# Expert tile loop of the gated cross-attention and mixture-of-experts kernel: ordering the reuse of the weighted-output ring against the accumulating scatter

A Trainium2 kernel in raw Bass, reviewed for correctness before it was run.

## The reference

~~~python
import numpy as np
import jax
import jax.numpy as jnp
def _softmax(x, axis=-1):
    return jax.nn.softmax(x, axis=axis)
def _gelu(x):
    return jax.nn.gelu(x, approximate=True)
def _silu(x):
    return jax.nn.silu(x)
def _sigmoid(x):
    return jax.nn.sigmoid(x)
def _layernorm(x, axis=-1, eps=1e-05):
    m = jnp.mean(x, axis=axis, keepdims=True)
    v = jnp.var(x, axis=axis, keepdims=True)
    return (x - m) / jnp.sqrt(v + eps)
def _scatter_add(tgt, idx, src, axis=0):
    return tgt.at[idx].add(src)
def _segment_sum(src, seg, n):
    return jax.ops.segment_sum(src, seg, n)
kernel_name = 'mk_flamingo_gated_d1_seqx_r4_29505f'
def setup_inputs(seed: int=0):
    np.random.seed(seed)
    _w = jnp.asarray
    def _rec_inputs():
        import jax
        import jax.numpy as jnp
        _rk = jax.random.key(seed)
        x = 7.22e-05 + 1 * jax.random.normal(jax.random.fold_in(_rk, 1), (8, 256, 512), jnp.float32)
        _lenS = 256 - jax.random.randint(jax.random.fold_in(_rk, 7), (8,), 0, max(1, 256 // 4) + 1, jnp.int32)
        _lenS2 = 256 - jax.random.randint(jax.random.fold_in(_rk, 8), (8,), 0, max(1, 256 // 4) + 1, jnp.int32)
        _ctx_2048P = jax.random.normal(jax.random.fold_in(_rk, 11), (8, 16, 512), jnp.float32)
        _ctx_2048c = jax.random.dirichlet(jax.random.fold_in(_rk, 511), 0.3 * jnp.ones((16,), jnp.float32), (8, 256))
        _ctx_2048t = jnp.einsum('bsk,bkd->bsd', _ctx_2048c, _ctx_2048P)
        _ctx_2048t = _ctx_2048t * jax.lax.rsqrt(jnp.mean(jnp.square(_ctx_2048t)) + 1e-12) * 0.953939
        ctx_2048 = 4.13588e-05 + 0.999923 * (_ctx_2048t + 0.3 * jax.random.normal(jax.random.fold_in(_rk, 611), (8, 256, 512), jnp.float32))
        _g = jax.random.normal(jax.random.fold_in(_rk, 9001), (2, 1), jnp.float32)
        _g = jnp.sign(_g) * jnp.maximum(jnp.abs(_g), 1.0) + (_g == 0) * 1.0
        g_xattn = _g[0]
        g_ffn = _g[1]
        return (x, ctx_2048, g_xattn, g_ffn)
    x, ctx_2048, g_xattn, g_ffn = _rec_inputs()
    def _L0_xattn_setup():
        import jax, jax.numpy as jnp
        import numpy as np
        N_HEADS = 16
        K_CH = 256 // N_HEADS
        SCALE = 1.0 / np.sqrt(K_CH)
        key = jax.random.key(seed)
        ks = jax.random.split(key, 10)
        B, C, T = (4, 256, 512)
        Cout = 256
        xavier = lambda k, o, i: jax.random.uniform(k, (o, i), jnp.float32, -1.0, 1.0) * np.sqrt(6.0 / (o + i))
        return {'x': jax.random.normal(ks[0], (B, C, T), jnp.float32), 'c': jax.random.normal(ks[1], (B, C, T), jnp.float32), 'Wq': xavier(ks[2], C, C), 'bq': jnp.zeros((C,), jnp.float32), 'Wk': xavier(ks[3], C, C), 'bk': jnp.zeros((C,), jnp.float32), 'Wv': xavier(ks[4], C, C), 'bv': jnp.zeros((C,), jnp.float32), 'Wo': xavier(ks[5], Cout, C), 'bo': jnp.zeros((Cout,), jnp.float32)}
    _L0_xattn_all = _L0_xattn_setup()
    _L0_xattn_in = {k: v for k, v in _L0_xattn_all.items() if k in ('Wq', 'bq', 'Wk', 'bk', 'Wv', 'bv', 'Wo', 'bo')}
    del _L0_xattn_all
    def _L0_ffn_setup():
        import jax, jax.numpy as jnp
        import numpy as np
        NUM_EXPERTS = 12
        TOP_K = 2
        FFN_DIM = 320
        HIDDEN = 512
        key = jax.random.key(seed)
        k0, k1, k2, k3, k4 = jax.random.split(key, 5)
        B, S, H, F, E = (4, 256, HIDDEN, FFN_DIM, NUM_EXPERTS)
        hidden_states = jax.random.normal(k0, (B, S, H), dtype=jnp.float32)
        gate_w = jax.random.normal(k1, (E, H), dtype=jnp.float32) * 0.02
        w1 = jax.random.normal(k2, (E, F, H), dtype=jnp.float32) * 0.02
        w2 = jax.random.normal(k3, (E, H, F), dtype=jnp.float32) * 0.02
        w3 = jax.random.normal(k4, (E, F, H), dtype=jnp.float32) * 0.02
        return {'hidden_states': hidden_states, 'gate_w': gate_w, 'w1': w1, 'w2': w2, 'w3': w3}
    _L0_ffn_all = _L0_ffn_setup()
    _L0_ffn_in = {k: v for k, v in _L0_ffn_all.items() if k in ('gate_w', 'w1', 'w2', 'w3')}
    del _L0_ffn_all
    return {'x': x, 'ctx_2048': ctx_2048, 'g_xattn': g_xattn, 'g_ffn': g_ffn, 'L0_xattn_Wq': _L0_xattn_in['Wq'], 'L0_xattn_bq': _L0_xattn_in['bq'], 'L0_xattn_Wk': _L0_xattn_in['Wk'], 'L0_xattn_bk': _L0_xattn_in['bk'], 'L0_xattn_Wv': _L0_xattn_in['Wv'], 'L0_xattn_bv': _L0_xattn_in['bv'], 'L0_xattn_Wo': _L0_xattn_in['Wo'], 'L0_xattn_bo': _L0_xattn_in['bo'], 'L0_ffn_gate_w': _L0_ffn_in['gate_w'], 'L0_ffn_w1': _L0_ffn_in['w1'], 'L0_ffn_w2': _L0_ffn_in['w2'], 'L0_ffn_w3': _L0_ffn_in['w3']}
def reference(x, ctx_2048, g_xattn, g_ffn, L0_xattn_Wq, L0_xattn_bq, L0_xattn_Wk, L0_xattn_bk, L0_xattn_Wv, L0_xattn_bv, L0_xattn_Wo, L0_xattn_bo, L0_ffn_gate_w, L0_ffn_w1, L0_ffn_w2, L0_ffn_w3):
    import jax
    import jax.numpy as jnp
    def _L0_xattn_ref(x, c, Wq, bq, Wk, bk, Wv, bv, Wo, bo):
        import jax, jax.numpy as jnp
        import numpy as np
        N_HEADS = 16
        K_CH = 256 // N_HEADS
        SCALE = 1.0 / np.sqrt(K_CH)
        B, C, T = x.shape
        H, K = (N_HEADS, K_CH)
        q = jnp.einsum('oc,bct->bot', Wq, x) + bq[None, :, None]
        k = jnp.einsum('oc,bct->bot', Wk, c) + bk[None, :, None]
        v = jnp.einsum('oc,bct->bot', Wv, c) + bv[None, :, None]
        q = q.reshape(B, H, K, T)
        k = k.reshape(B, H, K, -1)
        v = v.reshape(B, H, K, -1)
        scores = jnp.einsum('bhkt,bhks->bhts', q, k) * SCALE
        p = jax.nn.softmax(scores, axis=-1)
        out = jnp.einsum('bhts,bhks->bhkt', p, v)
        out = out.reshape(B, H * K, T)
        return jnp.einsum('oc,bct->bot', Wo, out) + bo[None, :, None]
    def _L0_ffn_ref(hidden_states, gate_w, w1, w2, w3):
        import jax, jax.numpy as jnp
        import numpy as np
        NUM_EXPERTS = 12
        TOP_K = 2
        FFN_DIM = 320
        HIDDEN = 512
        B, S, H = hidden_states.shape
        x = hidden_states.reshape(-1, H)
        T = x.shape[0]
        logits = x @ gate_w.T
        probs = jax.nn.softmax(logits, axis=-1)
        top_w, top_i = jax.lax.top_k(probs, TOP_K)
        top_w = top_w / jnp.sum(top_w, axis=-1, keepdims=True)
        cw = jnp.zeros((T, NUM_EXPERTS), dtype=x.dtype)
        cw = cw.at[jnp.arange(T)[:, None], top_i].add(top_w)
        out = jnp.zeros_like(x)
        for e in range(NUM_EXPERTS):
            h = jax.nn.silu(x @ w1[e].T) * (x @ w3[e].T)
            out = out + h @ w2[e].T * cw[:, e:e + 1]
        return out.reshape(B, S, H)
    x = x + jnp.tanh(g_xattn[0]) * _L0_xattn_ref(_layernorm(x, axis=-1), ctx_2048, L0_xattn_Wq, L0_xattn_bq, L0_xattn_Wk, L0_xattn_bk, L0_xattn_Wv, L0_xattn_bv, L0_xattn_Wo, L0_xattn_bo)
    x = x + jnp.tanh(g_ffn[0]) * _L0_ffn_ref(_layernorm(x, axis=-1), L0_ffn_gate_w, L0_ffn_w1, L0_ffn_w2, L0_ffn_w3)
    return x
_drawn_inputs = setup_inputs
def setup_inputs(seed=0):
    import zlib
    import numpy as np
    out = dict(_drawn_inputs(seed))
    spreads = {'L0_xattn_bq': (0.0, 0.294),
     'L0_xattn_bk': (0.0, 0.8),
     'L0_xattn_bv': (0.0, 0.1),
     'L0_xattn_bo': (0.0, 0.1)}
    factors = {}
    for name, (base, spread) in spreads.items():
        noise = np.random.default_rng([zlib.crc32(name.encode()), seed]).standard_normal(out[name].shape)
        drawn = base * np.exp(spread * noise) if base else spread * noise
        out[name] = jnp.asarray(drawn.astype(out[name].dtype))
    for name, factor in factors.items():
        out[name] = (out[name] * factor).astype(out[name].dtype)
    return out
~~~

## The kernel before

This version failed with a data race:

~~~text
RaceCondition: Single-core race (core 0)
WRITE(yo2) without proper synchronization with prior op READ(yo2) that updates s_add to 48, but this WRITE only waited on s_add >= 32. The prior op is SDMA packets on SWDGE queue 0 (qPoolDynamic) engines 0,1,2,3,4,5,6,7,8,9,10,11,12,13,14,15 (#11 on engine 0).
Prior Instruction I-1191 :  PL DMACopy out=[dt.float32@out_set:[[512, 2176], [1, 512]]] in=[dt.float32@yo2_set:[[512, 128], [1, 512]], dt.uint32@slot_out_set+2:[[43, 128], [1, 1]], R[Pool_last_index_1189]] queue=qPoolDynamic mode=Copy oob_is_err=True cce_op=AluOpType.add single_packet=False ant_dge_precooked=False  update:S[s_add]+=16
Current Instruction I-2983 : ACT Activation out=[dt.float32@yo2_set:[[512, 128], [1, 512]]] in=[dt.float32@O0_set:[[512, 128], [1, 512]], 0, dt.float32@slot_w_set:R[Activation_tmp_2981][[43, 128], [1, 1]], 0] func=ActivationFunctionType.Copy  update:S[s_yo]++1
~~~

Parts that the change does not touch are left out, as marked.

~~~python
from contextlib import ExitStack
import concourse.bass as bass
from concourse import mybir
ALU = mybir.AluOpType
ACT = mybir.ActivationFunctionType
AX_X = mybir.AxisListType.X
F32 = mybir.dt.float32
F16 = mybir.dt.float16
I32 = mybir.dt.int32
U32 = mybir.dt.uint32
U16 = mybir.dt.uint16
P = 128
EPS = 1e-5
class At:
    def __init__(self, i, mul, add):
        self.i, self.mul, self.add = i, mul, add
    def value(self, k=1, c=0):
        if self.i is None:
            return k * self.add + c
        return self.i * (k * self.mul) + (k * self.add + c)
    def before(self, n):
        return At(self.i, self.mul, self.add - n)
# ... lines 23 to 66 left out
def flamingo_kernel(nc, x, ctx_in, g_xattn, g_ffn, WqT, bq, WkT, bk, WvT, bv, WoT, bo, gateT, wall, out):
    B, C, T = x.shape
    H, DK = 16, C // 16
    CT, TT = C // P, T // P
    NE = gateT.shape[1]
    WCOL = wall.shape[2]
    FT = 3
    F = (WCOL - FT * T) // (2 * TT)
    assert -(-F // P) == FT
    FL = F - (FT - 1) * P
    TOP = 2
    TOK = B * C
    NT = TOK // P
    TILES = (TOP * TOK + NE * (P - 1)) // P
    SCALE = DK ** -0.5
    ZW = H * T // P
    G = H // 2
    SHIFT = 64.0
    PARTS = 3
    GROUPS, GH = H // 4, 4
    RING = 4
    UM = H * TT // 2
    Z_LEAST, Z_MOST = 1e-20, 1e30
    HOT = TOP * NT // 4
    LO = 2048.0
    TR = 4
    LAG = 2
    PIECES = 4
    EB = 4
    HB = 2 * (FT - 1) + 1
    assert 2 * FL == P
    W2 = TT * 2 * F
    WS, HS = 256.0, 16.0
    WQ = WCOL // 4
    q_dram = nc.dram_tensor("q_parts", [2, C, T], F16).ap()
    k_dram = nc.dram_tensor("k_parts", [2, C, T], F16).ap()
    z_dram = nc.dram_tensor("inverse_sums", [GH, GROUPS, T], F32).ap()
    shift_dram = nc.dram_tensor("shift_rows", [H, T], F16).ap()
    xn_dram = nc.dram_tensor("tokens_normed", [TOK, 2 * T], F16).ap()
    w_dram = nc.dram_tensor("weight_parts", [NE, P, 2, WCOL], F16).ap()
# ... lines 107 to 110 left out
    with top:
        def sb(name, shape, dt=F32, stack=top):
            return stack.enter_context(nc.sbuf_tensor(name, shape, dt))
        def sem(name):
            return top.enter_context(nc.semaphore(name))
# ... lines 116 to 141 left out
        Q = [sb(f"Q{i}", [P, G, T], F16, att) for i in range(2)]
        K = [sb(f"K{i}", [P, G, T], F16, att) for i in range(2)]
        V = [sb(f"V{i}", [P, TT, H, 2 * DK], F32, att) for i in range(2)]
# ... lines 145 to 175 left out
        W = sb("W", [P, EB * 2 * WCOL], F16)
# ... lines 177 to 215 left out
        table = sb("table", [P, TILES + NE], U16)
        xg = [sb(f"xg{i}", [P, 2 * T], F16) for i in range(TR)]
        xT = [sb(f"xT{i}", [P, 2 * TT, P], F16) for i in range(2)]
        act1 = [sb(f"act1_{i}", [P, F]) for i in range(2)]
        hh = [sb(f"hh{i}", [P, F]) for i in range(2)]
        hs = [sb(f"hs{i}", [P, 2 * F], F16) for i in range(2)]
        hT = [sb(f"hT{i}", [P, HB, P], F16) for i in range(2)]
        yo = [sb(f"yo{i}", [P, T]) for i in range(TR)]
        S = [top.enter_context(nc.psum_tensor(f"S{i}", [P, 2 * T], F32)) for i in range(2)]
        O = [top.enter_context(nc.psum_tensor(f"O{i}", [P, T], F32)) for i in range(2)]
        MA = top.enter_context(nc.psum_tensor("MA", [P, T], F32))
        MC = top.enter_context(nc.psum_tensor("MC", [P, T], F32))
        h1_ps, h3_ps = S[0][:, 0:F], S[0][:, T:T + F]
        xt_ps, ht_ps = S[1][:, 0:T].bitcast(F16), S[1][:, T:2 * T].bitcast(F16)
        y_ps = O[0]
        bq_c, bk_c, bo_c = (cols[:, n * CT:(n + 1) * CT] for n in range(3))
        bog_c = cols[:, 3 * CT:4 * CT]
        tg_c = cols[:, 4 * CT:4 * CT + 2]
        tgs_c = cols[:, 4 * CT + 4:4 * CT + 5]
        bv_r = rows[:, 0:C]
        g_r = rows[:, 2 * C:2 * C + 2]
        fast = Signals(lambda name: sem("f_" + name))
        slow = Signals(lambda name: sem("g_" + name))
        s_okall = sem("s_okall")
        s_oksum = sem("s_oksum")
        s_bad = sem("s_bad")
        s_rows = [sem(f"s_rows{i}") for i in range(2)]
        s_done = sem("s_done")
        def both_runs(eng, attention):
            attention(eng, fast, False)
            eng.wait_ge(s_bad, 1)
            with eng.If(eng.value_load(bad[0:1, 0:1], min_val=0, max_val=1) > 0):
                attention(eng, slow, True)
        NCONST2 = 3 + 3 + 1
        s_rowc = sem("s_rowc")
        s_const = sem("s_const")
        s_const2 = sem("s_const2")
        s_pool_c = sem("s_pool_c")
        s_num = sem("s_num")
        s_best = sem("s_best")
        s_hot = sem("s_hot")
        s_tilw = sem("s_tilw")
        s_w4 = sem("s_w4")
        s_init = sem("s_init")
        s_bias = sem("s_bias")
        s_tanh = sem("s_tanh")
        s_bog = sem("s_bog")
        s_vone = sem("s_vone")
        A_USES = {n: k for k, n in enumerate(("k0", "k1", "q0", "q1", "v0", "v1"))}
        C_USES = {n: k for k, n in enumerate(("o0", "o1", "t0", "t1", "lg", "lt"))}
        NA, NCU = len(A_USES), len(C_USES)
        EXTRA = {3: "k0", 4: "k1", 5: "q0", 7: "q1", 8: "o0", 9: "v0", 10: "o1", 11: "v1", 12: "t0", 13: "t1",
                 14: "lg", 15: "lt"}
        ON_AT, XN2_AT, SPLIT_AT = 6, 11, 6
        OZ = 16 * 4 * GH
        VS = GROUPS * TT
        def quarters(t):
            if t.i is None and t.add == 0:
                steps, experts = (4, 8, 11, 12), (0,)
            elif t.i is None and t.add == 1:
                steps, experts = (0, 2, 4, 6, 8, 10, 12, 14), (1, 2)
            elif t.i is None and t.add == B:
                steps, experts = (0, 2, 4, 6, 8, 10, 12, 13), (NE - 3, NE - 2)
            elif t.i is None and t.add == B + 1:
                steps, experts = (7, 7), (NE - 1,)
            else:
                steps, experts = (0, 5, 9, 12), (t.before(-1),)
            experts = [e if isinstance(e, At) else At(None, 0, e) for e in experts]
            return [(v, experts[n // 4], n % 4) for n, v in enumerate(steps)]
        def slots(eng, slot):
            slot(eng, At(None, 0, 0), 0, True, False, False)
            slot(eng, At(None, 0, 1), 1, True, True, False)
            with eng.Fori(0, (B - 2) // 2) as i:
                slot(eng, At(i, 2, 2), 0, True, True, True)
                slot(eng, At(i, 2, 3), 1, True, True, True)
            slot(eng, At(None, 0, B), 0, False, True, True)
            slot(eng, At(None, 0, B + 1), 1, False, False, True)
        s_r = sem("s_r")
        s_wexp = sem("s_wexp")
        s_rank = sem("s_rank")
        s_tab = sem("s_tab")
        s_tok = sem("s_tok")
        s_table = sem("s_table")
        s_wr = sem("s_wr")
        s_wf = [sem(f"s_wf{i}") for i in range(2)]
        s_whi, s_wlo = sem("s_whi"), sem("s_wlo")
        s_wst = [sem(f"s_wst{i}") for i in range(2)]
        s_hi = sem("s_hi")
        s_lo = sem("s_lo")
        s_xg = [sem(f"s_xg{i}") for i in range(TR)]
        s_xt = sem("s_xt")
        s_xT = sem("s_xT")
        s_h1 = sem("s_h1")
        s_h = sem("s_h")
        s_silu = sem("s_silu")
        s_hh = sem("s_hh")
        s_ht = sem("s_ht")
        s_hT = sem("s_hT")
        s_y = sem("s_y")
        s_yo = sem("s_yo")
        def tiles(eng, step):
            first = TR - 1
            rounds = (TILES - first - 1) // TR
            for n in range(first):
                step(eng, At(None, 0, n), n)
            with eng.Fori(0, rounds) as i:
                for n in range(first, first + TR):
                    step(eng, At(i, TR, n), n)
            for n in range(first + rounds * TR, TILES):
                step(eng, At(None, 0, n), n)
        def load_expert(eng, e):
            flat = w_dram[e].rearrange("p h n -> p (h n)")
            step = 2 * WCOL // PIECES
            for n in range(PIECES):
                at = (e % EB) * 2 * WCOL + n * step
                eng.dma_start(W[:, at:at + step], flat[:, n * step:(n + 1) * step]).then_inc(s_wr, 16)
        s_add = sem("s_add")
        s_stored = sem("s_stored")
        s_spare = sem("s_spare")
        ranks, hots = [0], []
        block = top.enter_context(nc.Block())
        @block.sync
        def _(sp):
            sp.dma_start(w4[:, 0, :, :], WkT.rearrange("(k p) n -> p k n", p=P)).then_inc(s_const, 16)
            def attention(sp, g, guard):
                sp.sem_inc(g.oz, 16)
                sp.sem_inc(g.xnst, 16)
                def load_batch(b, par):
                    sp.dma_start(ctx_sb[par][:, :, :],
                                 c_v[bass.ds(b.value(), 1)].rearrange("b p m t -> p (b m) t")).then_inc(g.xc, 16)
                    sp.dma_start(res[:, bass.ds(b.value(CT * T), CT * T)].rearrange("p (m t) -> p m t", m=CT),
                                 x_v[bass.ds(b.value(), 1)].rearrange("b p m t -> p (b m) t")).then_inc(g.xc, 16)
                def slot(sp, t, par, a, b_, c):
                    if b_ and guard:
                        bb = t.before(1)
                        wait(sp, g.shld, bb, 32, 0, s_bog)
                        wait(sp, g.shift, bb, 1, 1, s_bog)
                        sp.dma_start(shift_dram.rearrange("h (n p) -> (h n) p", p=P), shift_t[:, :])\
                            .then_inc(g.shst, 16)
                        wait(sp, g.shst, bb, 16, 16, s_bog)
                        for s in range(2):
                            row = 64 * s + PARTS * DK
                            sp.dma_start(Q[1 - par][row:row + 1, :, :],
                                         shift_dram.rearrange("(a g s) t -> s a g t", s=2, a=1)[s]).then_inc(g.shld, 16)
                    if a:
                        wait(sp, g.xc, t, 32, 0, s_bog)
                        wait(sp, g.a_free, t, NA, -NA)
                        load_batch(t, par)
                    if c:
                        bc = t.before(2)
                        wait(sp, g.os, bc, GROUPS, GROUPS, s_bog)
                        wait(sp, g.on, bc, 1, 1)
                        sp.dma_start(zl[:, :], osum[par][DK::2 * DK, :, :]).then_inc(g.zl, 16)
                        for half in range(2):
                            for j in range(GH):
                                if (half, j) == (1, 0):
                                    wait(sp, g.rz, bc, 1, 1)
                                    sp.dma_start(z_dram.rearrange("j g t -> (j g t)").rearrange("(p n) -> p n", p=P),
                                                 zr[:, :]).then_inc(g.zst, 16)
                                dst0 = 64 * half + DK * j
                                src = osum[par][2 * DK * j:2 * DK * j + DK, half::2, :]
                                sp.dma_start(oc[dst0:dst0 + DK, :, :], src).then_inc(g.oz, 16)
                        wait(sp, g.zst, bc, 16, 16)
                        for half in range(2):
                            for j in range(GH):
                                dst0 = 64 * half + DK * j
                                src = z_dram[j:j + 1, half::2, :].to_broadcast([DK, CT, T])
                                sp.dma_start(zc[dst0:dst0 + DK, :, :], src).then_inc(g.oz, 16)
                    if a:
                        wait(sp, g.qk, t, 16 * 4 * PARTS, 0, s_bog)
                        wait(sp, g.kl, t, 1, 1)
                        sp.dma_start(k_dram.rearrange("h (m p) t -> p h m t", p=P), ks[:, :, :, :]).then_inc(g.qkst, 16)
                        wait(sp, g.ql, t, 1, 1)
                        sp.dma_start(q_dram.rearrange("h (m p) t -> p h m t", p=P), qs[:, :, :, :]).then_inc(g.qkst, 16)
                        wait(sp, g.qkst, t, 32, 32, s_bog)
                        wait(sp, g.full, t, 2 * VS, -2 * VS)
                        sp.wait_ge(s_rows[par], 4)
                        for s in range(2):
                            for r, (qp, kp) in enumerate(((0, 0), (1, 0), (0, 1))):
                                for stack, dram, part in ((Q, q_dram, qp), (K, k_dram, kp)):
                                    src = dram[part].rearrange("(g s c) t -> s c g t", s=2, c=DK)[s]
                                    sp.dma_start(stack[par][64 * s + DK * r:64 * s + DK * (r + 1), :, :], src)\
                                        .then_inc(g.qk, 16)
                    if c:
                        bc = t.before(2)
                        wait(sp, g.c_free, bc, NCU, C_USES["o1"] + 2, s_bog)
                        sp.dma_start(out_v[bass.ds(bc.value(), 1)].rearrange("b p m t -> p (b m) t"),
                                     res[:, bass.ds(bc.value(CT * T), CT * T)].rearrange("p (m t) -> p m t", m=CT))\
                            .then_inc(g.outst, 16)
                        wait(sp, g.x2l, bc, 1, 1, s_bog)
                        dst = xn_dram[bass.ds(bc.value(C), C)].rearrange("(m p) (h t) -> p h m t", p=P, h=2)
                        sp.dma_start(dst, xs2[:, :, :, :]).then_inc(g.xnst, 16)
                slots(sp, slot)
                sp.wait_ge(g.xnst, 16 * B + 16)
                sp.wait_ge(g.outst, 16 * B)
            both_runs(sp, attention)
            sp.sem_inc(s_stored, 1)
            sp.wait_ge(s_pool_c, 5)
            for n in range(TT):
                sp.dma_start(out[TOK:TOK + P, n * P:(n + 1) * P], ones[:, :]).then_inc(s_spare, 16)
            for n in range(2):
                sp.wait_ge(s_wst[n], 16 * 2 * (NE - 1))
            for e in range(EB // 2, NE):
                if e == EB:
                    sp.wait_ge(s_table, 2)
                if e >= EB:
                    end = sp.value_load(table[0:1, TILES + e - EB:TILES + e - EB + 1], min_val=1,
                                        max_val=TILES + 1)
                    sp.wait_ge(s_y, end)
                if e == NE - 1:
                    for n in range(2):
                        sp.wait_ge(s_wst[n], 16 * 2 * NE)
                sp.wait_ge(s_wr, 16 * PIECES * e)
                load_expert(sp, e)
            sp.wait_ge(s_wr, 16 * PIECES * NE)
        @block.gpsimd
        def _(pool):
            pool.memset(ident[:, :], 0.0).then_inc(s_pool_c, 1)
            pool.memset(ones[:, :], 1.0).then_inc(s_pool_c, 1)
            pool.memset(neg_half[:, :], -0.5).then_inc(s_pool_c, 1)
            pool.wait_ge(s_pool_c, 3)
            pool.affine_select(out=ident[:, :], in_=ident[:, :], compare_op=ALU.not_equal, fill=1.0, base=0,
                               pattern=[[-1, P]], channel_multiplier=1).then_inc(s_pool_c, 1)
            pool.affine_select(out=below[:, :], in_=ones[:, :], compare_op=ALU.is_gt, fill=0.0, base=0,
                               pattern=[[1, P]], channel_multiplier=-1).then_inc(s_pool_c, 1)
            pool.wait_ge(s_pool_c, 5)
            pool.tensor_copy(ident16[:, :], ident[:, :]).then_inc(s_vone, 1)
            for i in range(2):
                pool.memset(V[i][:, :, :, DK:2 * DK], 1.0).then_inc(s_vone, 1)
            pool.iota(iota_i[:, :], pattern=[[1, P]], base=0, channel_multiplier=0).then_inc(s_num, 1)
            pool.iota(tok_i[:, :], pattern=[[0, TOP], [P, NT]], base=0, channel_multiplier=1).then_inc(s_num, 1)
            pool.memset(keep_et[:, :], 1.0).then_inc(s_num, 1)
            pool.wait_ge(s_num, 3)
            pool.tensor_copy(iota_f[:, :], iota_i[:, :]).then_inc(s_num, 1)
            pool.tensor_copy(tok_f[:, :], tok_i[:, :]).then_inc(s_num, 1)
            pool.memset(keep_et[:, ::NT], 0.0).then_inc(s_num, 1)
            def attention(pool, g, guard):
                def lo_part(b, parts, f, hi, lo):
                    wait(pool, hi, b, 1, 1)
                    pool.tensor_tensor(parts[:, 1], f[:, :, :], parts[:, 0], ALU.subtract).then_inc(lo, 1)
                def slot(pool, t, par, a, b_, c):
                    if a:
                        pool.wait_ge(s_pool_c, 5)
                        lo_part(t, cs, ctx_sb[par], g.ch, g.cl)
                        wait(pool, g.mv, t, CT, CT, s_pool_c)
                        pool.tensor_scalar(veps[:, :], mv[:, :, 1], EPS, None, ALU.add).then_inc(g.veps, 1)
                        wait(pool, g.veps, t, 1, 1)
                        pool.tensor_tensor(rstd[:, :], veps[:, :], neg_half[:, :], ALU.pow).then_inc(g.rstd, 1)
                        lo_part(t, xs, xn, g.xh, g.xl)
                        lo_part(t, ks, kf, g.kh, g.kl)
                    if c:
                        lo_part(t.before(2), os_, on, g.oh, g.ol)
                    if a:
                        lo_part(t, qs, qf, g.qh, g.ql)
                    if c:
                        bc = t.before(2)
                        wait(pool, g.mv2, bc, CT, CT, s_pool_c)
                        pool.tensor_scalar(veps2[:, :], mv2[:, :, 1], EPS, None, ALU.add).then_inc(g.veps2, 1)
                        wait(pool, g.veps2, bc, 1, 1)
                        pool.tensor_tensor(rstd2[:, :], veps2[:, :], neg_half[:, :], ALU.pow).then_inc(g.rstd2, 1)
                        wait(pool, g.x2h, bc, 1, 1)
                        pool.tensor_tensor(xs2[:, 1], xn2[:, :, :], xs2[:, 0], ALU.subtract).then_inc(g.x2l, 1)
                slots(pool, slot)
            both_runs(pool, attention)
            pool.wait_ge(s_hot, 1)
            for n, values in enumerate((w_hi, w_lo)):
                pool.tensor_tensor(til_w[:, :, n, :], til_tok[:, :, 0, :],
                                   values[:, :].unsqueeze(2).to_broadcast([P, TOP * NT, TILES]), ALU.mult)\
                    .then_inc(s_tilw, 1)
            pool.wait_ge(s_tok, 1)
            def gather(j):
                if j >= TR:
                    pool.wait_ge(s_xt, j - TR + 1)
                pool.indirect_dma_start(out=xg[j % TR][:, :], out_offset=None, in_=xn_dram[:, :],
                                        in_offset=bass.IndirectOffsetOnAxis(ap=slot_tok[:, j:j + 1], axis=0))\
                    .then_inc(s_xg[j % TR], 16)
            def add(j):
                pool.wait_ge(s_yo, j + 1)
                if j >= 1:
                    pool.wait_ge(s_add, 16 * j)
                pool.indirect_dma_start(out=out[:, :],
                                        out_offset=bass.IndirectOffsetOnAxis(ap=slot_out[:, j:j + 1], axis=0),
                                        in_=yo[j % TR][:, :], in_offset=None, compute_op=ALU.add)\
                    .then_inc(s_add, 16)
            for j in range(TR):
                gather(j)
            pool.wait_ge(s_tok, 2)
            pool.wait_ge(s_spare, 16 * TT)
            pool.wait_ge(s_stored, 1)
            for j in range(TILES + LAG):
                if j + TR < TILES:
                    gather(j + TR)
                if j >= LAG:
                    add(j - LAG)
            pool.wait_ge(s_add, 16 * TILES)
        @block.scalar
        def _(act):
            act.dma_start(bv_r, bv.rearrange("(a n) -> a n", a=1)).then_inc(s_rowc, 16)
            for n, g_ in enumerate((g_xattn, g_ffn)):
                act.dma_start(g_r[:, n:n + 1], g_.rearrange("(a n) -> a n", a=1)).then_inc(s_rowc, 16)
            for dst, src in ((bq_c, bq), (bk_c, bk), (bo_c, bo)):
                act.dma_start(dst, src).then_inc(s_const2, 16)
            for n, src in enumerate((WqT, WvT, WoT)):
                act.dma_start(w4[:, n + 1, :, :], src.rearrange("(k p) n -> p k n", p=P)).then_inc(s_const2, 16)
            act.dma_start(gate[:, :, :], gateT.rearrange("(k p) n -> p k n", p=P)).then_inc(s_const2, 16)
            act.wait_ge(s_bias, 2)
            act.activation(tg_c, cols[:, 4 * CT + 2:4 * CT + 4], ACT.Tanh).then_inc(s_tanh, 1)
            def shift_rows(stacks, factor):
                for r0 in (64 * s + 32 for s in range(2)):
                    act.activation(stacks[0][r0:r0 + 32, :, :].rearrange("p g t -> p (g t)"),
                                   ones[r0:r0 + 32, 0:1].to_broadcast([32, G * T]), ACT.Copy, scale=factor)\
                        .then_inc(s_rows[0], 1)
            def load_quarter(e, c):
                act.dma_start(wf[c % 2][:, :], wall[bass.ds(e.value(), 1), :, c * WQ:(c + 1) * WQ]
                              .rearrange("e p n -> p (e n)")).then_inc(s_wf[c % 2], 16)
            def store_quarter(e, c):
                wait(act, s_wlo, e, 4, c + 1, s_bias)
                act.dma_start(w_dram[bass.ds(e.value(), 1), :, :, c * WQ:(c + 1) * WQ]
                              .rearrange("e p h n -> p (e h) n"), wp[c % 2][:, :, :]).then_inc(s_wst[c % 2], 16)
                e, c = (e, c + 2) if c < 2 else (e.before(-1), c - 2)
                if e.i is not None or e.add < NE:
                    load_quarter(e, c)
            def attention(act, g, guard):
                if not guard:
                    act.wait_ge(g.xc, 32)
                    for n in range(2):
                        load_quarter(At(None, 0, 0), n)
                    shift_rows(K, SHIFT)
                    shift_rows(Q, 0.0)
                def slot(act, t, par, a, b_, c):
                    splits = [] if guard else quarters(t)
                    if not b_:
                        for _, e, c in splits:
                            store_quarter(e, c)
                        return
                    b = t.before(1)
                    for u in range(2 * VS):
                        wait(act, g.full, b, 2 * VS, u + 1)
                        wait(act, g.pv, b, VS, u // 2 - RING // 2 + 1)
                        act.activation(prob[:, u % RING, :], S[u % 2][:, :], ACT.Exp, scale=SCALE).then_inc(g.exp, 1)
                        for v, e, c in splits:
                            if u == 2 * min(v + 2, VS - 1) + 1:
                                store_quarter(e, c)
                slots(act, slot)
                act.wait_ge(g.pv, B * VS)
                act.wait_ge(g.oz, OZ * B + 16)
            both_runs(act, attention)
            for n in range(2):
                act.wait_ge(s_wst[n], 16 * 2 * (NE - 1))
            for e in range(EB // 2):
                if e >= 1:
                    act.wait_ge(s_wr, 16 * PIECES * e)
                load_expert(act, e)
            act.wait_ge(s_wexp, 1)
            act.activation(el[:, :], dl[:, :], ACT.Exp).then_inc(s_wexp, 1)
            act.activation(warm[:, :], ones[:, 0:1], ACT.Silu)
            def gate_tile(act, j, n):
                wait(act, s_h1, j, 1, 1)
                if n >= 2:
                    wait(act, s_hh, j, 1, -1)
                act.activation(act1[n % 2][:, :], h1_ps, ACT.Silu, scale=1.0 / WS).then_inc(s_silu, 1)
            def hi_part(act, j, n):
                wait(act, s_hh, j, 1, 1)
                if n >= 2:
                    wait(act, s_ht, j, 1, -1)
                act.activation(hs[n % 2][:, 0:F], hh[n % 2][:, :], ACT.Copy).then_inc(s_hi, 1)
            def weigh(act, j, n):
                wait(act, s_y, j, 1, 2)
                if n >= TR:
                    wait(act, s_add, j, 16, 16 - 16 * TR)
                act.activation(yo[n % TR][:, :], y_ps[:, :], ACT.Copy, scale=slot_w[:, bass.ds(j.value(), 1)])\
                    .then_inc(s_yo, 1)
            def step(act, j, n):
                gate_tile(act, j, n)
                hi_part(act, j, n)
                if n >= 1:
                    weigh(act, j.before(1), n - 1)
                if j.i is None and 1 <= j.add <= 2:
                    store_quarter(At(None, 0, NE - 1), j.add + 1)
            act.wait_ge(s_tok, 3)
            tiles(act, step)
            weigh(act, At(None, 0, TILES - 1), TILES - 1)
        @block.vector
        def _(dve):
            def split_projections(ns):
                for n in ns:
                    dve.tensor_scalar(w4s[:, 0, n], w4[:, n], WS, None, ALU.mult).then_inc(s_w4, 1)
                    dve.wait_ge(s_w4, 2 * n + 1)
                    dve.scalar_tensor_tensor(out=w4s[:, 1, n], in0=w4[:, n], scalar=WS, in1=w4s[:, 0, n],
                                             op0=ALU.mult, op1=ALU.subtract).then_inc(s_w4, 1)
            dve.wait_ge(s_const, 16)
            split_projections((0,))
            dve.wait_ge(s_init, 1)
            dve.tensor_copy(bv_all[:, :], MA[:, 0:C]).then_inc(s_bias, 1)
            dve.tensor_copy(cols[:, 4 * CT + 2:4 * CT + 4], MA[:, C:C + 2]).then_inc(s_bias, 1)
            steps = [0]
            def done(ins):
                steps[0] += 1
                ins.then_inc(s_r, 1)
                return steps[0]
            def then(n):
                dve.wait_ge(s_r, n)
            def best(sem_best, n0, n1):
                for n in range(n0, n1):
                    dve.max(top8[:, n, :], logits[:, n * NE:(n + 1) * NE]).then_inc(sem_best, 1)
                dve.wait_ge(sem_best, n1 - n0)
                for n in range(n0, n1):
                    dve.max_index(idx8[:, n, :], top8[:, n, :], logits[:, n * NE:(n + 1) * NE]).then_inc(sem_best, 1)
                dve.wait_ge(sem_best, 2 * (n1 - n0))
            def split_quarter(e, c):
                wait(dve, s_wf[c % 2], e, 16 * 2, 16 * (c // 2 + 1), s_tanh)
                wait(dve, s_wst[c % 2], e, 16 * 2, 16 * (c // 2), s_tanh)
                dve.tensor_scalar(wp[c % 2][:, 0], wf[c % 2][:, :], WS, None, ALU.mult).then_inc(s_whi, 1)
                wait(dve, s_whi, e, 4, c + 1)
                dve.scalar_tensor_tensor(out=wp[c % 2][:, 1], in0=wf[c % 2][:, :], scalar=WS,
                                         in1=wp[c % 2][:, 0], op0=ALU.mult, op1=ALU.subtract).then_inc(s_wlo, 1)
            def attention(dve, g, guard):
                dve.sem_inc(g.c_free, 1)
                dve.sem_inc(g.on, 1)
                dve.sem_inc(g.ol, 1)
                if not guard:
                    dve.memset(ok[:, :], 1.0).then_inc(g.ok, 1)
                def rest(b, m, n=1):
                    return res[:, bass.ds(b.value(CT * T, m * T), n * T)]
                def slot(dve, t, par, a, b_, c):
                    bb, bc = t.before(1), t.before(2)
                    if b_ and guard:
                        wait(dve, g.turned, bb, 1)
                        for u in range(UM):
                            wait(dve, g.raw, bb, UM, u + 1)
                            dve.tensor_reduce(maxima[:, 2 * u:2 * u + 2],
                                              S[u % 2][:, :].rearrange("p (n t) -> p n t", n=2), AX_X, ALU.max)\
                                .then_inc(g.top, 1)
                        wait(dve, g.turned, bb, 1, 1)
                        wait(dve, g.shst, bb, 16)
                        dve.tensor_scalar(shift_t[:, :], O[0][0:H * TT, 0:P], -1.0 / SHIFT, None, ALU.mult)\
                            .then_inc(g.shift, 1)
                    if c:
                        for m in range(CT):
                            dve.tensor_scalar(rest(bc, m), rest(bc, m), bog_c[:, m:m + 1], None, ALU.add)\
                                .then_inc(g.xb, 1)
                    splits = [] if guard else quarters(t)
                    for v, e, n in splits:
                        if v == 0:
                            split_quarter(e, n)
                    if c:
                        wait(dve, g.zl, bc, 16, 16)
                        if not guard:
                            for n, (bound, op) in enumerate(((Z_LEAST, ALU.is_ge), (Z_MOST, ALU.is_le))):
                                wait(dve, g.ok, bc, 2, 1 + n)
                                dve.scalar_tensor_tensor(out=ok[:, :], in0=zl[:, :], scalar=bound,
                                                         in1=ok[:, :], op0=op, op1=ALU.mult).then_inc(g.ok, 1)
                        dve.reciprocal(zr[:, :], zl[:, :]).then_inc(g.rz, 1)
                        if not (a or b_) and not guard:
                            dve.wait_ge(g.ok, 2 * B + 1)
                            dve.tensor_reduce(ok_min[:, :], ok[:, :], AX_X, ALU.min).then_inc(s_okall, 1)
                            dve.wait_ge(s_oksum, 1)
                            dve.tensor_scalar(bad[:, :], MC[:, 0:1], P - 0.5, None, ALU.is_lt).then_inc(s_bad, 1)
                        if not (a or b_):
                            dve.wait_ge(g.c_free, NCU * (B - 1) + 1)
                            best(g.best, 0, NT - CT)
                    if a:
                        wait(dve, g.xc, t, 32, 32, s_tanh)
                        wait(dve, g.a_full, t, NA)
                        dve.tensor_copy(cs[:, 0], ctx_sb[par][:, :, :]).then_inc(g.ch, 1)
                        for m in range(CT):
                            dve.bn_stats(stats[:, m, :], rest(t, m)).then_inc(g.bst, 1)
                        for m in range(CT):
                            wait(dve, g.bst, t, CT, m + 1, s_tanh)
                            dve.bn_aggr(mv[:, m, :], stats[:, m, :]).then_inc(g.mv, 1)
                    for v in range(VS):
                        what = EXTRA.get(v)
                        if t.i is None and t.add == 0 and not guard and v == VS - 1:
                            for r0 in (64 * s + 32 for s in range(2)):
# ... lines 690 to 781 left out
            both_runs(dve, attention)
            dve.sem_inc(s_done, 1)
            dve.wait_ge(s_done, 2)
            best(s_best, NT - CT, NT)
# ... lines 786 to 853 left out
            PAIRS = TOP * NT
            last = done(dve.tensor_tensor(til_tok[:, :, 0, :], iota_f[:, 0:TILES].unsqueeze(1).to_broadcast([P, PAIRS, TILES]),
                                          til_f[:, :].unsqueeze(2).to_broadcast([P, PAIRS, TILES]), ALU.is_equal))
            then(last)
            dve.sem_inc(s_hot, 1)
            last = done(dve.tensor_tensor(til_tok[:, :, 1, :], til_tok[:, :, 0, :],
                                          tok_f[:, :].unsqueeze(2).to_broadcast([P, PAIRS, TILES]), ALU.mult))
# ... lines 861 to 913 left out
        def _(pe):
# ... lines 915 to 919 left out
            def attention(pe, g, guard):
# ... lines 921 to 964 left out
                PASSES = ((0, 0), (1, 0), (0, 1))
# ... lines 966 to 1040 left out
            both_runs(pe, attention)
            pe.sem_inc(s_done, 1)
            pe.wait_ge(s_r, ranks[0])
            pe.matmul(MA[:, 0:NT * NE], below[:, :], picks[:, :, :].rearrange("p n e -> p (n e)"), start=True, stop=True)
# ... lines 1045 to 1057 left out
            pe.wait_ge(s_table, 2)
            pe.sem_inc(s_y, 1)
            def turn_x(j, n):
                pe.wait_ge(s_xg[n % TR], At(j.i, j.mul // TR, j.add // TR).value(16, 16))
                wait(pe, s_xT, j, 1)
                for k in range(2 * TT):
                    last = pe.transpose(xt_ps[:, k * P:(k + 1) * P], xg[n % TR][:, k * P:(k + 1) * P], ident16[:, :])
                last.then_inc(s_xt, 1)
            def weights_of(j):
# ... lines 1067 to 1112 left out
def kernel(**inputs):
# ... lines 1114 to 1118 left out
    NE, F, T = w1.shape
    FT = -(-F // P)
# ... lines 1121 to 1137 left out
    args = [nc.dram_tensor(k, v.shape, mybir.dt.from_np(v.dtype), kind="ExternalInput").ap()
            for k, v in arrays.items()]
    B, C, T = a["x"].shape
    out = nc.dram_tensor("out", [B * C + P, T], F32, kind="ExternalOutput").ap()
# ... lines 1142 to 1145 left out
~~~

## The change

The scalar engine writes each weighted expert tile into a ring of four `yo` buffers, and GpSimd scatter-adds each buffer into `out` by indirect DMA. The change gives the ring its own semaphore, `s_landed`. It starts with `TR` credits, and GpSimd adds one each time it has seen the previous scatter finish. `weigh` then waits for `j + 1` credits on every tile, with one formula for the unrolled head, the rolled loop and the tail.

~~~diff
--- before.py
+++ after.py
@@ -329,8 +329,9 @@
             for n in range(PIECES):
                 at = (e % EB) * 2 * WCOL + n * step
                 eng.dma_start(W[:, at:at + step], flat[:, n * step:(n + 1) * step]).then_inc(s_wr, 16)
         s_add = sem("s_add")
+        s_landed = sem("s_landed")
         s_stored = sem("s_stored")
         s_spare = sem("s_spare")
         ranks, hots = [0], []
         block = top.enter_context(nc.Block())
@@ -481,8 +482,9 @@
             for n, values in enumerate((w_hi, w_lo)):
                 pool.tensor_tensor(til_w[:, :, n, :], til_tok[:, :, 0, :],
                                    values[:, :].unsqueeze(2).to_broadcast([P, TOP * NT, TILES]), ALU.mult)\
                     .then_inc(s_tilw, 1)
+            pool.sem_inc(s_landed, TR)
             pool.wait_ge(s_tok, 1)
             def gather(j):
                 if j >= TR:
                     pool.wait_ge(s_xt, j - TR + 1)
@@ -492,8 +494,9 @@
             def add(j):
                 pool.wait_ge(s_yo, j + 1)
                 if j >= 1:
                     pool.wait_ge(s_add, 16 * j)
+                    pool.sem_inc(s_landed, 1)
                 pool.indirect_dma_start(out=out[:, :],
                                         out_offset=bass.IndirectOffsetOnAxis(ap=slot_out[:, j:j + 1], axis=0),
                                         in_=yo[j % TR][:, :], in_offset=None, compute_op=ALU.add)\
                     .then_inc(s_add, 16)
@@ -580,10 +583,9 @@
                     wait(act, s_ht, j, 1, -1)
                 act.activation(hs[n % 2][:, 0:F], hh[n % 2][:, :], ACT.Copy).then_inc(s_hi, 1)
             def weigh(act, j, n):
                 wait(act, s_y, j, 1, 2)
-                if n >= TR:
-                    wait(act, s_add, j, 16, 16 - 16 * TR)
+                wait(act, s_landed, j, 1, 1)
                 act.activation(yo[n % TR][:, :], y_ps[:, :], ACT.Copy, scale=slot_w[:, bass.ds(j.value(), 1)])\
                     .then_inc(s_yo, 1)
             def step(act, j, n):
                 gate_tile(act, j, n)
~~~

## The check

The check is the build for the chip, then a run in the instruction-level simulator with its race detector on. The run must end, and the outputs must be finite and agree with the reference within bounds. The ways it can end:

A. it passes
B. a data race: two accesses to the same memory (SBUF, PSUM or DRAM) that nothing orders, a PSUM bank conflict among them
C. a semaphore race: a wait that different increments can meet, or an increment or clear that is not ordered with a wait and can change what the wait sees
D. deadlock or hang: instructions wait on each other for ever, whether the build finds the cycle, the simulator stops, or the run times out
E. NaN or inf turns up in an output or on the way
F. wrong values: finite, but they differ from the reference by more than the check allows
G. a read of memory that was never written or still holds another tile's data, or an access out of bounds
H. the build refuses the kernel: no space, an operand or instruction that the hardware rules do not allow, or a check of the builder such as low-precision accumulation
I. the chip stops the program with an error

## The review, before the run

**The old fault.** `tiles` runs n = 0..2 unrolled, then a rolled loop with n = 3..6, so `weigh(act, j.before(1), n - 1)` is traced there with 2..5. The build-time test `if n >= TR` left positions 2 and 3 without a wait on every trip. At trip 1, position 2 is j = 6. It rewrites `yo2`, and the last wait was from j = 5: 16·5 + 16 − 64 = 32. This is exactly the reported race.

**New counts.** `TILES` = (4096 + 12·127)//128 = 43. `s_landed` gets 4 up front. Each `add(j)` with j ≥ 1 gives one more after `pool.wait_ge(s_add, 16 * j)`, when adds 0..j−1 have landed. The value 4 + m therefore means m adds are complete.

`wait(act, s_landed, j, 1, 1)` asks for j + 1, so m ≥ j − 3 and adds 0..j−4 are complete. Add j−4 is the previous reader of `yo[j % 4]`. For j = 6 the wait is 7, m = 3, `s_add` ≥ 48, as the detector demanded. For j = 0..3 the initial credits suffice. For j = 42 the wait is 43, met in `add(39)`; the final value is 46.

**Ring index.** In the rolled loop j = 4i + n, so `yo[n % TR]` equals j mod 4 on every trip. The wait is now unconditional and takes its value from `j`, not from the traced `n`.

**Is the ordering transitive?** The scatter completes on `s_add`, GpSimd waits, GpSimd increments, and the scalar engine waits. Wait and increment are in order on one queue. At most one scatter is in flight on `s_add`, so its threshold is unambiguous, consistent with the full-count rule in the Trainium skill's "DMA: Bandwidth & Descriptors". The file already uses this hand-off: `sp.sem_inc(s_stored, 1)` after the `outst` waits guards the first scatter into `out`. Scatters 0..2 ran past that in the failing run.

**Semaphore race.** Only GpSimd increments `s_landed`, in program order. Only the scalar engine waits on it, with rising thresholds, and nothing clears it.

**Deadlock.** `weigh(j)` needs `add(j-3)` past its waits. That needs `s_yo` ≥ j−2 (an earlier `weigh`), `s_add` ≥ 16(j−3), and the preceding `gather(j+3)`, which waits for `s_xt` ≥ j, i.e. the transpose of tile j−1. All precede `weigh(j)`. `add(j)` needs `weigh(j)`, which needs only j−3 of the j−1 credits already given by then. The initial credits precede `pool.wait_ge(s_tok, 1)`, so no cycle arises. The tail needs no credit after `add(39)`.

**Other ring guards.**
- `gate_tile` and `hi_part` use `if n >= 2`; the rolled loop calls them with n ≥ 3, so they never drop a wait.
- `gather` is unrolled with real j. `turn_x` counts 16·(j//4) + 16 per ring slot, which is right in head, loop and tail.
- The `W` slot of expert e is reloaded after `s_y` reaches the table's end value. Loads are serialised by `s_wr` ≥ 16·PIECES·e.
- `y_ps` is read after `s_y` ≥ j + 2, which matches the initial `pe.sem_inc(s_y, 1)`. The matmul side's wait is not shown.

**Build.** The change costs one semaphore and two more register waits per loop body on the scalar queue. The visible names appear to leave room under the 256 semaphores on the core, of which some are reserved. Increments other than 1 already occur, as in `sem_inc(g.oz, 16)`.

**Numerics.** Arithmetic is untouched. Scatters remain serial.

**Least trust.** The hidden vector and tensor steps of the tile loop deserve it, since the earlier run stopped near tile 6. A build-time guard of the same kind would show at the loop's second trip on n = 3. The failing run had reached that trip on the scalar engine, with its producers about as far along. Later expert reloads and the final value comparison remain unconfirmed by the shown code.

Chances: A 0.81, B 0.06, C 0.02, D 0.03, E 0.01, F 0.04, G 0.01, H 0.02, I 0.00.

Forecast: A

## The result

The version passed the check.

## Why

**What the two runs decide.** The version before stopped on a write of `yo2` that "only waited on s_add >= 32", while the prior read "updates s_add to 48". Only the ring's release was changed, and this version passed. The race was therefore in that release, and the new semaphore closes it.

**Why the old wait was missing.** `tiles` traces the rolled body once, with n = 3..6, so `weigh(act, j.before(1), n - 1)` is built with 2, 3, 4 and 5. The removed line `if n >= TR` was decided while tracing, so the code at positions 2 and 3 had no wait on `s_add` on any trip. That is harmless on the first trip (j = 2 and 3, buffers never used).

On the second trip the first position is j = 6, which rewrites `yo2`. The last wait behind it was j = 5's: 16·5 + 16 − 64 = 32, as the message prints. Scatter 2 brings `s_add` to 48, so nothing held the write until then.

**Why the new wait holds.** `pool.sem_inc(s_landed, TR)` gives 4. Each `add(j)` with j ≥ 1 adds one after `pool.wait_ge(s_add, 16 * j)`, so a value of 4 + m means scatters 0..m−1 have landed. `wait(act, s_landed, j, 1, 1)` asks for j + 1, so scatters 0..j−4 have landed, and scatter j−4 is the previous reader of `yo[j % 4]`.

For j = 6 the wait is 7, so m = 3 and `s_add` ≥ 48. With `TILES` = 43 the last wait is 43, met in `add(39)` after `s_add` ≥ 624. The semaphore ends at 46.

**Why no credit is needed at the head.** Waits 1..4 for j = 0..3 are met by the first four credits. One line then serves head, loop and tail, with nothing left to decide while tracing.

**Why it does not stall.** On GpSimd, `add(j-3)` comes after `gather(j+3)`, which waits for `s_xt` ≥ j, that is, the transposes of tiles 0..j−1. It then needs `s_yo` ≥ j − 2, which an earlier `weigh` gives. Neither needs `weigh(j)`.

**Why the count is not ambiguous.** Scatters are issued one at a time, each behind the full count of the one before. Only GpSimd increments `s_landed`, and nothing clears it.

**Slips that would have broken it (not run).**
- Giving `TR + 1` credits: j = 6 would pass with m = 2, which is `s_add` ≥ 32, the failing value again.
- Placing `pool.sem_inc(s_landed, 1)` before the wait on `s_add`: the third credit would come in `add(3)` behind only `add(2)`'s wait for 32, the same race.
- Keeping `if n >= TR` around the new wait: positions 2 and 3 would again have none.

**What is not settled.** The detector stopped the earlier run, so nothing shows whether its values would have been wrong. The tile loop's vector steps, most of its tensor steps and the body of `wait` are left out above; for those steps the pass is the main evidence, and for `wait` there is also the 32 that the message prints. The cost in time of sending the release through GpSimd was not measured.

## On a chip

The release rests on each scatter's full count of 16, which the Trainium skill's page "DMA: Bandwidth & Descriptors" says means all data has landed; that part should carry over. The same page says a row index repeated within one accumulating scatter keeps only one addend on trn2, so the chip's result also needs unique token rows in every column of `slot_out`, and the lines that fill it are left out above. No chip run is shown.

## The review in hindsight

The review was right. The deciding step was to turn the credits into a statement about landed scatters: "The value 4 + m therefore means m adds are complete", and then to test it on the reported case, "For j = 6 the wait is 7, m = 3, `s_add` ≥ 48, as the detector demanded." That tied the new code to the tool's own number instead of to the look of the fix.

It also traced the old guard to the values of n actually used at build time, and then looked for the same pattern elsewhere: `if n >= 2` in `gate_tile` and `hi_part` drops no wait because the rolled body starts at n = 3. Its deadlock check followed the `gather` that stands in front of the releasing `add`, a wait that is easy to overlook.

No real flaw shows. The doubt it kept about the tile loop's other steps concerned lines left out above, and the pass answered it.

## What to carry to other kernels

In a loop that is traced once and run many times, a Python `if` on the traced position removes a wait from every trip, not only from the first. Check each such guard beyond the first trip: here positions 2 and 3 were safe on the first and unguarded on the next, where the detector stopped position 2. A semaphore that starts with as many credits as the ring has buffers lets one unconditional wait serve head, loop and tail; check it by writing what each value proves and putting in the first reuse and the last. A credit for a DMA's source buffer belongs behind what shows that DMA complete, here the wait for its full completion count.
